# A change to a kernel

A Trainium2 kernel in raw Bass. Each change is traced through the code before it is run; then its result is given, and at the end why.

## The kernel

This version passes the check below. Parts that the changes do not touch are left out, as marked.

~~~python
from contextlib import ExitStack
import numpy as np
import concourse.bass as bass
from concourse import mybir
P = 128
D = 256
H = 4
C = D // H
KD = D // P
HV = C + 1
VALS = H * HV
BATCH = 16
ROWS = 32
RW = H * ROWS
# ... lines 15 to 19 left out
NODE_AHEAD = 5
# ... lines 21 to 23 left out
I32 = mybir.dt.int32
# ... lines 25 to 27 left out
class Shapes:
    def __init__(self, nodes, edges, attrs):
# ... lines 30 to 34 left out
        self.steps = -(-(self.full_tiles + self.blocks) // BATCH) * BATCH
        self.groups = -(-self.steps // P)
        self.table = self.groups * P
        self.batches = self.steps // BATCH
        self.ka = -(-attrs // 32) * 16
        assert nodes <= NOWHERE and self.blocks + 1 <= P
class Phase:
# ... lines 42 to 47 left out
    def sb(self, name, shape, dtype=F32):
        return self.stack.enter_context(self.nc.sbuf_tensor(f"{self.name}_{name}", shape, dtype))
    def psum(self, name):
        return self.stack.enter_context(self.nc.psum_tensor(f"{self.name}_{name}", [P, 512], F32))
    def sem(self, name):
        self.signals.append(self.nc.alloc_semaphore(name=f"{self.name}_{name}"))
        return self.signals[-1]
    def sems(self, name, n):
        return [self.sem(f"{name}{i}") for i in range(n)]
# ... lines 57 to 61 left out
def rows_of(table, index):
    return dict(in_=table, in_offset=bass.IndirectOffsetOnAxis(ap=index, axis=0))
class Numbers:
    def __init__(self, e, name, row, most):
        self.e, self.row, self.most = e, row, most
# ... lines 67 to 73 stand in the diff
    B1 = B + 1
    k = {}
    def sb(name, shape, dtype=F32):
        k[name] = keep.enter_context(nc.sbuf_tensor(name, shape, dtype))
        return k[name]
    ident = sb("ident", [P, P])
    iota = sb("iota", [P, P])
    own = sb("own", [P, 1])
# ... lines 82 to 93 stand in the diff
        below = ph.sb("below", [B1, s.tiles])
        bound = ph.sb("bound", [P, 1])
        step_no = ph.sb("step_no", [P, G])
        col = ph.sb("col", [B1, 4])
        tile_i = ph.sb("tile_i", [B1, 1], I32)
        cut_i = ph.sb("cut_i", [B1, P], I32)
# ... lines 100 to 102 left out
        part = ph.sb("part", [P, B1], I32)
# ... lines 104 to 113 left out
        before = ph.sb("before", [P, G])
        base = ph.sb("base", [P, G])
        tile_of = ph.sb("tile_of", [P, G], I32)
        dst_i = ph.sb("dst_i", [P, G, P], I32)
        src_i = ph.sb("src_i", [P, G, P], I32)
# ... lines 119 to 125 left out
        quads = ph.sb("quads", [1, 4, S])
        link = ph.sb("link", [1, S + 1])
        same = ph.sb("same", [1, S])
        link_pen = ph.sb("link_pen", [1, S + 1])
        single = ph.sb("single", [1, 2, S])
# ... lines 131 to 134 left out
        firsts_got, cut_got, rows_got = ph.sem("firsts_got"), ph.sem("cut_got"), ph.sems("rows_got", G)
        ident_made, counted_off, acc_clear = ph.sem("ident_made"), ph.sem("counted_off"), ph.sem("acc_clear")
        tiles_found, starts_made, starts_spread, reckoned = (
            ph.sem(n) for n in ("tiles_found", "starts_made", "starts_spread", "reckoned"))
        floated, located, penned, turn_done, src_taken, others_taken = (
            ph.sem(n) for n in ("floated", "located", "penned", "turn_done", "src_taken", "others_taken"))
        quad_set, quad_turned, quad_down, quad_stored, quads_got = (
            ph.sem(n) for n in ("quad_set", "quad_turned", "quad_down", "quad_stored", "quads_got"))
        linked, stored = ph.sem("linked"), ph.sem("stored")
        with nc.Block() as block:
            @block.sync
            def _(e):
                e.dma_start(firsts_i[:], t["dst_first"].to_broadcast([B1, s.tiles])).then_inc(firsts_got, 16)
# ... lines 148 to 155 left out
                e.dma_start(quads[:].rearrange("p a s -> p (a s)"),
                            quad_table.rearrange("a s -> (a s)").unsqueeze(0)).then_inc(quads_got, 16)
                e.wait_ge(linked, 6)
                e.dma_start(pens[:, 0:1].rearrange("s o -> o s"), link_pen[:, 0:S], allow_slow_non_contiguous=True).then_inc(stored, 16)
                e.dma_start(pens[:, P:P + 1].rearrange("s o -> o s"), link_pen[:, 1:S + 1],
                            allow_slow_non_contiguous=True).then_inc(stored, 16)
                e.wait_ge(linked, 9)
                e.dma_start(singles.unsqueeze(0), single[:]).then_inc(stored, 16)
                e.wait_ge(stored, 16 * (2 * G + 3))
            @block.gpsimd
            def _(e):
                e.iota(bound[:], pattern=[[0, 1]], base=0, channel_multiplier=P,
                       allow_small_or_imprecise_dtypes=True).then_inc(counted_off, 1)
                e.iota(step_no[:], pattern=[[P, G]], base=0, channel_multiplier=1,
                       allow_small_or_imprecise_dtypes=True).then_inc(counted_off, 1)
                e.iota(iota[:], pattern=[[1, P]], base=0, channel_multiplier=0,
# ... lines 172 to 177 stand in the diff
                                pattern=[[-1, P]], channel_multiplier=1).then_inc(ident_made, 1)
                e.wait_ge(tiles_found, 5)
                e.indirect_dma_start(out=cut_i[:], out_offset=None,
                                     **rows_of(t["dst_tiles"], tile_i[:, 0:1])).then_inc(cut_got, 16)
# ... lines 182 to 205 left out
                    e.transpose(turned[g % 2][:, P:2 * P], w[:, g, :], ident[:]).then_inc(turn_done, 1)
                e.wait_ge(quad_set, 2 * G + 2)
                e.transpose(quad_up[0:4 * G, 0:P], quad[:].rearrange("p a g -> p (a g)"), ident[:]).then_inc(quad_turned, 1)
            @block.vector
# ... lines 210 to 216 stand in the diff
                e.tensor_reduce(col[:, 0:1], below[:], AXIS.X, ALU.add).then_inc(tiles_found, 1)
                e.wait_ge(tiles_found, 3)
                e.tensor_scalar(col[:, 1:2], col[:, 0:1], -1.0, 0.0, ALU.add, ALU.max).then_inc(tiles_found, 1)
                e.wait_ge(tiles_found, 4)
# ... lines 221 to 228 left out
                e.scalar_tensor_tensor(start_wide[:], col[:, 1:2].to_broadcast([B1, P]), float(P),
                                       col[:, 2:3].to_broadcast([B1, P]), ALU.mult, ALU.add).then_inc(starts_made, 1)
# ... lines 231 to 239 left out
                e.tensor_scalar(part[:], begin[:], float(P - 1), None, ALU.add).then_inc(reckoned, 1)
# ... lines 241 to 248 left out
                e.tensor_tensor(count[:], count[:], shift[:], ALU.mult).then_inc(reckoned, 1)
# ... lines 250 to 255 left out
                e.memset(delta[:], float(2 * NOWHERE)).then_inc(reckoned, 1)
                e.wait_ge(reckoned, 14)
                e.tensor_tensor(delta[:, 0:B - 1], shift[:, 1:], shift[:, 0:B - 1], ALU.subtract).then_inc(reckoned, 1)
                e.tensor_tensor(past[:], upto[:].unsqueeze(1).to_broadcast([P, G, B]),
                                step_no[:].unsqueeze(2).to_broadcast([P, G, B]), ALU.is_le).then_inc(reckoned, 1)
                e.wait_ge(reckoned, 16)
                e.tensor_tensor(past_by[:], past[:], delta[:].unsqueeze(1).to_broadcast([P, G, B]), ALU.mult).then_inc(reckoned, 1)
# ... lines 263 to 267 left out
                e.tensor_scalar(tile_of[:], moved[:], float(s.tiles - 1), None, ALU.min).then_inc(reckoned, 1)
                e.tensor_scalar(quad[:, 3, :], moved[:], float(s.tiles - 1), None, ALU.min).then_inc(quad_set, 1)
                e.tensor_reduce(before[:], past[:], AXIS.X, ALU.add).then_inc(reckoned, 1)
                e.wait_ge(reckoned, 21)
                e.tensor_scalar(quad[:, 2, :], before[:], float(B - 1), None, ALU.min).then_inc(quad_set, 1)
                e.tensor_scalar(base[:], before[:], float(B - 1), float(-P), ALU.min, ALU.mult).then_inc(reckoned, 1)
                e.wait_ge(reckoned, 22)
                for g in range(G):
# ... lines 276 to 285 left out
                    e.tensor_scalar(pen[:, g, :], pen[:, g, :], -BIG, None, ALU.mult).then_inc(penned, 1)
# ... lines 287 to 292 left out
                e.tensor_tensor(same[:, 1:], quads[:, 2, 1:], quads[:, 2, 0:S - 1], ALU.is_equal).then_inc(linked, 1)
                e.wait_ge(linked, 2)
                e.tensor_tensor(link[:, 1:S], quads[:, 0, 1:], quads[:, 1, 0:S - 1], ALU.is_equal).then_inc(linked, 1)
                e.wait_ge(linked, 3)
                e.tensor_tensor(link[:, 1:S], link[:, 1:S], same[:, 1:], ALU.mult).then_inc(linked, 1)
                e.wait_ge(linked, 4)
                e.tensor_scalar(link_pen[:], link[:], -1.0, BIG, ALU.add, ALU.mult).then_inc(linked, 1)
                e.tensor_tensor(same[:], quads[:, 0, :], quads[:, 1, :], ALU.is_equal).then_inc(linked, 1)
                e.wait_ge(linked, 6)
                e.tensor_tensor(single[:, 0, :], same[:], link[:, 0:S], ALU.mult).then_inc(linked, 1)
                e.tensor_tensor(single[:, 1, :], same[:], link[:, 1:S + 1], ALU.mult).then_inc(linked, 1)
# ... lines 304 to 312 stand in the diff
                    e.wait_ge(turn_done, g + 1)
                    e.activation(local[:, g * P:(g + 1) * P], turned[g % 2][:, 0:P], ACT.Copy).then_inc(others_taken, 1)
                    e.activation(weight[:, g * P:(g + 1) * P], turned[g % 2][:, P:2 * P], ACT.Copy).then_inc(others_taken, 1)
    return k
class BlockProduct:
    def __init__(self, ph, s, cols, w, biases, table, psum):
# ... lines 319 to 322 left out
        self.bias = ph.sb("block_bias", [P, len(biases), D])
        self.rows = ph.sb("block_rows", [P, 2, D])
        self.cols_got, self.stored = ph.sems("block_cols_got", 2), ph.sems("block_stored", 2)
        self.w_got, self.bias_made, self.product_done, self.added = (
            ph.sem(n) for n in ("block_w_got", "block_bias_made", "block_product", "block_added"))
        self.due = {i: b for i in range(s.steps) for b in range(i * s.blocks // s.steps, (i + 1) * s.blocks // s.steps)}
    def load_weights(self, e):
        e.dma_start(self.w[:], self.w_table).then_inc(self.w_got, 16)
        for n, bias in enumerate(self.biases):
            e.dma_start(self.bias[:, n, :], bias.to_broadcast([P, D])).then_inc(self.w_got, 16)
        self.load(e, 0)
    def load(self, e, b):
        if b < self.s.blocks:
            if b >= 2:
                e.wait_ge(self.product_done, b - 1)
            e.dma_start(self.cols[:, b % 2, :, :], self.cols_table[:, :, b * P:(b + 1) * P]).then_inc(self.cols_got[b % 2], 16)
    def make_bias(self, e):
        e.wait_ge(self.w_got, 16 * (1 + len(self.biases)))
        for n in range(1, len(self.biases)):
            if n > 1:
                e.wait_ge(self.bias_made, n - 1)
            e.tensor_tensor(self.bias[:, 0, :], self.bias[:, 0, :], self.bias[:, n, :], ALU.add).then_inc(self.bias_made, 1)
    def multiply(self, e, b):
# ... lines 346 to 348 left out
        if b:
            e.wait_ge(self.added, b)
        e.matmul(self.psum, self.cols[:, b % 2, 0, :], self.w[:, 0, :], start=True, stop=False)
        e.matmul(self.psum, self.cols[:, b % 2, 1, :], self.w[:, 1, :], start=False, stop=True).then_inc(self.product_done, 1)
    def add(self, e, b):
# ... lines 354 to 358 left out
        e.tensor_tensor(self.rows[:, b % 2, :], self.psum, self.bias[:, 0, :], ALU.add).then_inc(self.added, 1)
    def store(self, e, b):
        e.wait_ge(self.added, b + 1)
# ... lines 362 to 365 left out
def edge_pass_weighted(nc, k, t, s, own_table):
    T, AHEAD, R, SUMS = s.steps, 8, 6, 4
    with Phase(nc, "e0") as ph:
        x = ph.sb("x", [P, AHEAD, D])
        mask = ph.sb("mask", [P, R, P])
        own = BlockProduct(ph, s, t["x_cols"], t["w1"], [t["b1"], t["b2"]], own_table, ph.psum("own")[:, 0:D])
        sums = [ph.psum(f"sum{u}") for u in range(SUMS)]
        x_got = ph.sems("x_got", AHEAD)
        masked, summed, added = ph.sem("masked"), ph.sem("summed"), ph.sem("added")
        acc = k["acc"]
        with nc.Block() as block:
# ... lines 377 to 385 left out
            def _(e):
                for i in range(T):
                    if i >= AHEAD:
                        e.wait_ge(summed, i - AHEAD + 1)
# ... lines 390 to 392 left out
            def _(e):
                for i in range(T):
# ... lines 395 to 397 left out
                    e.wait_ge(masked, i + 1)
                    if i >= SUMS:
                        e.wait_ge(added, i - SUMS + 1)
                    e.matmul(sums[i % SUMS][:, 0:D], mask[:, i % R, :], x[:, i % AHEAD, :],
                             start=True, stop=True).then_inc(summed, 1)
            @block.vector
            def _(e):
                where = Numbers(e, "e0_where", k["acc_row"], (s.blocks - 1) * VALS)
                own.make_bias(e)
                for i in range(T + 3):
                    if i < T:
                        if i >= R:
                            e.wait_ge(summed, i - R + 1)
                        e.tensor_scalar(mask[:, i % R, :], k["iota"][:], k["local"][:, i:i + 1], k["weight"][:, i:i + 1],
                                        ALU.is_equal, ALU.mult).then_inc(masked, 1)
                    n = i - 3
                    if n >= 0:
                        rows = acc[:, bass.ds(where.at(n), D)]
                        e.wait_ge(summed, n + 1)
                        if n:
                            e.wait_ge(added, n)
                        e.tensor_tensor(rows, rows, sums[n % SUMS][:, 0:D], ALU.add).then_inc(added, 1)
                    if i in own.due:
                        own.add(e, own.due[i])
class NodeTools:
    def __init__(self, ph, n):
# ... lines 424 to 428 left out
        self.eps_set, self.stats_done, self.spread_done, self.root_done, self.inverted, self.normal = (
            ph.sem(n) for n in ("eps_set", "stats_done", "spread_done", "root_done", "inverted", "normal"))
# ... lines 431 to 439 left out
    def root(self, e, b):
# ... lines 441 to 444 left out
        e.activation(self.rs[:, u:u + 1], self.mv[:, u, 1:2], ACT.Sqrt, bias=self.eps[:, 0:1]).then_inc(self.root_done, 1)
# ... lines 446 to 449 left out
    def normalize(self, e, b, out, x):
        u = b % self.n
        e.wait_ge(self.inverted, b + 1)
        e.tensor_scalar(out, x, self.mv[:, u, 0:1], self.rs[:, u:u + 1], ALU.subtract, ALU.mult).then_inc(self.normal, 1)
class Turn:
    def __init__(self, ph, k, name):
# ... lines 456 to 458 left out
        self.turned, self.copied = ph.sem(f"{name}_turned"), ph.sem(f"{name}_copied")
# ... lines 460 to 464 left out
    def copy(self, e, b):
        e.wait_ge(self.turned, b + 1)
        e.activation(self.cols[:, b % 2, :, :].rearrange("p a n -> p (a n)"), self.psum[:, 0:KD * P],
                     ACT.Copy).then_inc(self.copied, 1)
class Project:
    PARTS = (0, 2 * D), (2 * D, 3 * D)
    def __init__(self, ph, k, s, t, conv, turn, kv_table, cols_table):
# ... lines 472 to 474 left out
        self.bias = ph.sb("b_proj", [P, 3 * D])
# ... lines 476 to 478 left out
        self.w_got = ph.sem("proj_w_got")
        self.done, self.added = ph.sems("proj_done", 2), ph.sems("proj_added", 2)
    def load_weights(self, e):
        e.dma_start(self.w[:], self.w_table[:, :, 0:3 * D]).then_inc(self.w_got, 16)
        e.dma_start(self.bias[:], self.b_table[:, 0:3 * D].to_broadcast([P, 3 * D])).then_inc(self.w_got, 16)
# ... lines 484 to 491 left out
    def multiply(self, e, b):
# ... lines 493 to 495 left out
        for half, (lo, hi) in enumerate(self.PARTS):
            if b:
                e.wait_ge(self.added[half], b)
# ... lines 499 to 502 left out
    def add_bias(self, e, b, half):
# ... lines 504 to 507 left out
        if half == 0:
            if b >= 2:
                e.wait_ge(self.rows_stored[b % 2], 16 * (b // 2))
            e.tensor_tensor(self.rows[:, b % 2, :], self.psum[0][:], self.bias[:, lo:hi], ALU.add).then_inc(self.added[0], 1)
# ... lines 512 to 521 left out
def node_pass_resnorm(nc, k, t, s, own_table, x1_table, kv_table, cols_table):
    B = s.blocks
    acc = k["acc"]
    with Phase(nc, "n0") as ph:
# ... lines 526 to 528 left out
        own = ph.sb("own", [P, NODE_AHEAD, D])
# ... lines 530 to 538 left out
        w_got, y_done, lin_done, summed, leaked, squared, norm_done, floored, flipped, scaled, zeroed = (
# ... lines 540 to 543 left out
        with nc.Block() as block:
            @block.sync
            def _(e):
                def load(b):
                    u = b % NODE_AHEAD
                    if b >= NODE_AHEAD:
                        e.wait_ge(scaled, b - NODE_AHEAD + 1)
                    e.dma_start(x[:, u, :], t["x_rows"][b * P:(b + 1) * P, :]).then_inc(x_got[u], 16)
                    e.dma_start(own[:, u, :], own_table[b * P:(b + 1) * P, :]).then_inc(x_got[u], 16)
# ... lines 553 to 644 left out
            def _(e):
                for b in range(B + 2):
# ... lines 647 to 653 left out
                    if in_range(b - 1):
                        u = (b - 1) % 2
                        e.wait_ge(leaked, b)
                        e.activation(o[:, u, :], o2[:, u, :], ACT.Square, accum_out=ss[:, u:u + 1]).then_inc(squared, 1)
# ... lines 658 to 660 left out
class ConvRows:
    def __init__(self, ph, k, s, skip_table, n):
# ... lines 663 to 667 left out
        self.bounded, self.flipped, self.divided, self.added = (
            ph.sem(n) for n in ("bounded", "flipped", "divided", "added"))
    def sums(self, b):
        return self.k["acc"][:, b * VALS:(b + 1) * VALS].rearrange("p (h c) -> p h c", h=H)
    def load(self, e, b):
        u = b % NODE_AHEAD
        if b >= NODE_AHEAD:
            e.wait_ge(self.added, b - NODE_AHEAD + 1)
        e.dma_start(self.skip[:, u, :], self.skip_table[b * P:(b + 1) * P, :]).then_inc(self.skip_got[u], 16)
    def bound(self, e, b):
        if b >= self.n:
            e.wait_ge(self.divided, b - self.n + 1)
        e.tensor_scalar(self.rec[:, b % self.n, :], self.sums(b)[:, :, C], SUM_EPS, None, ALU.add).then_inc(self.bounded, 1)
# ... lines 681 to 684 left out
    def divide(self, e, b):
        u = b % self.n
        e.wait_ge(self.flipped, b + 1)
        e.tensor_tensor(self.rows[:, u, :].rearrange("p (h c) -> p h c", h=H), self.sums(b)[:, :, 0:C],
                        self.rec[:, u, :].unsqueeze(2).to_broadcast([P, H, C]), ALU.mult).then_inc(self.divided, 1)
    def add(self, e, b):
# ... lines 691 to 693 left out
        e.tensor_tensor(self.rows[:, u, :], self.rows[:, u, :], self.skip[:, v, :], ALU.add).then_inc(self.added, 1)
def node_pass_hidden(nc, k, t, s, skip_table, kv_table, cols_table):
    B = s.blocks
    with Phase(nc, "n1") as ph:
# ... lines 698 to 700 left out
        rectified, zeroed = ph.sem("rectified"), ph.sem("zeroed")
        rows = conv.rows
        with nc.Block() as block:
# ... lines 704 to 715 left out
            def _(e):
                for b in range(B):
                    e.wait_ge(conv.divided, b + 1)
                    e.memset(k["acc"][:, b * VALS:(b + 1) * VALS], 0.0).then_inc(zeroed, 1)
# ... lines 720 to 731 left out
            def _(e):
                def hidden(b):
# ... lines 734 to 739 left out
                    e.wait_ge(conv.added, b + 1)
# ... lines 741 to 753 left out
def node_pass_last(nc, k, t, s, skip_table, x1_table, out):
    B, N = s.blocks, 4
    with Phase(nc, "n2") as ph:
# ... lines 757 to 760 left out
        x1_got, out_stored, summed = ph.sems("x1_got", NODE_AHEAD), ph.sems("out_stored", N), ph.sem("summed")
        rows = conv.rows
        pairs = [[b for b in (first, first + 1) if b < B] for first in range(0, B, 2)]
        with nc.Block() as block:
            @block.sync
            def _(e):
                def load(b):
                    u = b % NODE_AHEAD
                    conv.load(e, b)
                    if b >= NODE_AHEAD:
                        e.wait_ge(summed, b - NODE_AHEAD + 1)
                    e.dma_start(x1[:, u, :], x1_table[b * P:(b + 1) * P, :]).then_inc(x1_got[u], 16)
                for b in range(NODE_AHEAD):
                    load(b)
                for pair in pairs:
# ... lines 776 to 779 left out
                    for b in pair:
                        if b + NODE_AHEAD < B:
                            load(b + NODE_AHEAD)
# ... lines 783 to 785 left out
            def _(e):
                def add_x1(b):
                    e.wait_ge(conv.added, b + 1)
                    e.wait_ge(x1_got[b % NODE_AHEAD], 16 * (b // NODE_AHEAD + 1))
                    e.tensor_tensor(rows[:, b % N, :], rows[:, b % N, :], x1[:, b % NODE_AHEAD, :], ALU.add).then_inc(summed, 1)
                def statistics(b):
                    e.wait_ge(summed, b + 1)
# ... lines 793 to 820 left out
                        tools.spread(e, b)
            @block.scalar
            def _(e):
                for b in range(B):
# ... lines 825 to 832 stand in the diff
    with Phase(nc, name) as ph:
# ... lines 834 to 843 stand in the diff
        ex = ph.sb("ex", [P, 2, H, ROWS])
        pe_e = [ph.psum("e0"), ph.psum("e1")]
        pe_q = [ph.psum("q0"), ph.psum("q1")]
        sums = [ph.psum("sum0"), ph.psum("sum1")]
        back, small = ph.psum("back"), ph.psum("small")
        cols, w_skip, b_skip, skip_table = skip_of
        skip = BlockProduct(ph, s, cols, w_skip, [b_skip], skip_table, back[:, 2 * P:2 * P + D])
        flat = small[:, 2 * RW:2 * RW + P]
        factor = small[:, 3 * RW:3 * RW + H]
        pen = ph.sb("pen", [P, 2, P + 1])
        lr = ph.sb("lr", [P, 2, P])
        fw = ph.sb("fw", [P, P])
        mx = ph.sb("mx", [P, P])
        ends = ph.sb("ends", [P, 2])
        over = ph.sb("over", [1, 2, 2, RW])
        row_f = ph.sb("row_f", [1, RW])
        row_b = ph.sb("row_b", [1, RW])
        out_f = ph.sb("out_f", [1, RW + 2])
        out_b = ph.sb("out_b", [1, RW + 2])
        old = ph.sb("old", [1, H])
        scale = ph.sb("scale", [1, 2, H])
        rescale = ph.sb("rescale", [P, H])
# ... lines 866 to 873 stand in the diff
        exp_done, edge_rows, back_done, ex_done = (ph.sem(n) for n in ("exp_done", "edge_rows", "back_done", "ex_done"))
        drop_done, scale_done, history, drop_set = (ph.sem(n) for n in ("drop_done", "scale_done", "history", "drop_set"))
        factor_done, factor_set, rescaled = ph.sem("factor_done"), ph.sem("factor_set"), ph.sem("rescaled")
# ... lines 877 to 883 stand in the diff
                e.wait_ge(skip.added, done)
        def by_head(row):
            return row.rearrange("p (h r) -> p h r", h=H)[:, :, 1:1 + BATCH]
        END = T + LAG + 3
        with nc.Block() as block:
            @block.sync
            def _(e):
                tile = Numbers(e, f"{name}_tile", k["tile_row"], s.tiles - 1)
                def load_attrs(i):
                    n = tile.at(i)
                    if i >= NE:
                        e.wait_ge(e_done, i - NE + 1)
                    e.dma_start(ea[:, i % NE, :], t["attr_tiles"][bass.ds(n, 1), :, :].rearrange("o k c -> (o k) c")
                                ).then_inc(ea_got[i % NE], 16)
                def load_spots(c):
                    if c >= 2:
                        e.wait_ge(picked, (c - 1) * CH // QUAD)
                    e.dma_start(spots[:, c % 2, :], locals16[c * CH:(c + 1) * CH, :].rearrange("s c -> (s c)").unsqueeze(0)
                                .to_broadcast([P, CH * P])).then_inc(spots_got[c % 2], 16)
                def load_runs(j):
# ... lines 904 to 907 left out
                    for h in range(H):
                        e.dma_start(pen[ROWS * h + 1:ROWS * h + 1 + BATCH, j % 2, :],
                                    pens[j * BATCH:(j + 1) * BATCH, 0:P + 1]).then_inc(runs_got[j % 2], 16)
                    for way in range(2):
                        e.dma_start(by_head(over[:, j % 2, way, :]),
                                    singles[way:way + 1, j * BATCH:(j + 1) * BATCH].unsqueeze(1)
                                    .to_broadcast([1, H, BATCH])).then_inc(runs_got[j % 2], 16)
# ... lines 915 to 920 left out
                for i in range(T):
                    if i + NE - 1 < T:
                        load_attrs(i + NE - 1)
                    if i % CH == 4 and i // CH >= 1 and i // CH + 1 < T // CH:
                        load_spots(i // CH + 1)
                    if i % BATCH == 0:
                        load_runs(i // BATCH)
                    if i in skip.due:
                        skip.load(e, skip.due[i] + 1)
                        skip.store(e, skip.due[i])
# ... lines 931 to 941 stand in the diff
            @block.tensor
            def _(e):
                chosen = Numbers(e, f"{name}_chosen", k["q_row"], (s.blocks - 1) * D)
# ... lines 945 to 951 stand in the diff
                def query(i):
                    rows = k["q"][:, bass.ds(chosen.at(i), D)]
                    e.wait_ge(picked, i // QUAD + 1)
                    if i >= 2:
                        e.wait_ge(dots_done, i - 1)
                    c, at = i // QUAD % 2, i % QUAD * P
                    e.matmul(pe_q[i % 2][:, 0:D], pick[:, c, at:at + P], rows, start=True, stop=True).then_inc(q_done, 1)
                def softmax(j, step, i):
                    if step == 0:
                        e.wait_ge(dots_done, (j + 1) * BATCH)
                        if j:
                            e.wait_ge(lr_done, j)
                            e.wait_ge(history, j)
                        if j >= 2:
                            e.wait_ge(factor_set, j - 1)
                        e.transpose(flat, logit[:, j % 2, :, :].rearrange("p h r -> p (h r)"), ident[:]).then_inc(flat_done, 1)
                    elif step == 2:
                        e.wait_ge(mx_inner, j + 1)
                        e.transpose(small[0:1, 0:RW], mx[:, P - 1:P], ident[:])
                        e.transpose(small[0:1, RW:2 * RW], mx[:, 0:1], ident[:]).then_inc(ends_up, 1)
                    elif step == 4:
                        e.wait_ge(outs_done, j + 1)
                        if j:
                            e.wait_ge(ex_done, j)
                        skips_added(e, i)
                        e.transpose(back[:, P:P + 1], out_f[0:1, 0:RW], ident[0:1, 0:1])
                        e.transpose(back[:, P + 1:P + 2], out_b[0:1, 1:1 + RW], ident[0:1, 0:1]).then_inc(across, 1)
                    elif step == 6:
                        e.wait_ge(mx_done, j + 1)
                        e.transpose(small[0:1, 0:RW], mx[:, 0:1], ident[:])
                        e.transpose(small[0:1, RW:2 * RW], mx[:, P - 1:P], ident[:]).then_inc(edge_rows, 1)
                    elif step == 7:
                        e.wait_ge(exp_done, j + 1)
                        e.wait_ge(ends_down, j + 1)
                        skips_added(e, i)
                        e.transpose(back[:, 0:P], lr[:, j % 2, :], ident[:]).then_inc(back_done, 1)
                def sum_up(n):
                    j = n // BATCH
                    e.wait_ge(masked, n + 1)
                    if n % BATCH == 0 and j:
                        e.wait_ge(drop_set, j)
                        e.wait_ge(history, j + 1)
                        e.matmul(factor, mask[0:1, n % R, :], scale[0:1, j % 2, :], start=True, stop=True).then_inc(factor_done, 1)
                    e.wait_ge(weighed, n + 1)
                    if n >= 2:
                        e.wait_ge(added, n - 1)
                    e.matmul(sums[n % 2][:, 0:VALS], mask[:, n % R, :], vals[:, n % R, :],
                             start=True, stop=True).then_inc(summed, 1)
                e.wait_ge(w_got, 16)
                edge_product(0)
                query(0)
                for i in range(END):
                    if i + 1 < T:
# ... lines 1005 to 1014 stand in the diff
                        softmax(j, step, i)
                    if 0 <= i - LAG - 1 < T:
                        sum_up(i - LAG - 1)
            @block.vector
            def _(e):
                where = Numbers(e, f"{name}_where", k["acc_row"], (s.blocks - 1) * VALS)
                e.memset(logit[:], 0.0).then_inc(cleared, 1)
                e.memset(pen[:], 0.0).then_inc(cleared, 1)
                for row in (over, row_f, row_b, out_f, out_b, old):
                    e.memset(row[:], -BIG).then_inc(cleared, 1)
# ... lines 1025 to 1054 stand in the diff
                    return e.tensor_tensor_scan(fw[:], pen[:, j % 2, 0:P], lr[:, j % 2, :], initial, ALU.add, ALU.max)
                def backward(j, initial):
                    return e.tensor_tensor_scan(mx[:, ::-1], pen[:, j % 2, 1:P + 1][:, ::-1], fw[:, ::-1], initial,
                                                ALU.add, ALU.max)
                def softmax(j, step):
                    if step == 1:
# ... lines 1061 to 1070 left out
                    elif step == 3:
                        e.wait_ge(ends_up, j + 1)
                        if j:
                            e.wait_ge(outs_done, j)
                            e.wait_ge(across, j)
                            e.wait_ge(history, j)
                        e.tensor_copy(by_head(row_f[:]), by_head(small[0:1, 0:RW])).then_inc(rows_in, 1)
                        e.tensor_copy(by_head(row_b[:]), by_head(small[0:1, RW:2 * RW])).then_inc(rows_in, 1)
                        e.wait_ge(rows_in, 2 * j + 2)
                        e.tensor_tensor_scan(out_f[:, 1:1 + RW], over[:, j % 2, 0, :], row_f[:], -BIG, ALU.add, ALU.max)
                        e.tensor_tensor_scan(out_b[:, 0:RW][:, ::-1], over[:, j % 2, 1, :][:, ::-1], row_b[:, ::-1], -BIG,
                                             ALU.add, ALU.max).then_inc(outs_done, 1)
                    elif step == 5:
                        e.wait_ge(across, j + 1)
                        e.tensor_copy(ends[:], back[:, P:P + 2]).then_inc(ends_down, 1)
                        e.wait_ge(ends_down, j + 1)
# ... lines 1087 to 1091 left out
                    elif step == 6:
                        e.wait_ge(mx_done, j + 1)
                        e.tensor_tensor(lr[:, j % 2, :], lr[:, j % 2, :], mx[:], ALU.subtract).then_inc(less_max, 1)
                    elif step == 7:
                        first = small[0:1, 0:RW].rearrange("p (h r) -> p h r", h=H)[:, :, 1]
                        final = small[0:1, RW:2 * RW].rearrange("p (h r) -> p h r", h=H)[:, :, BATCH]
                        e.wait_ge(edge_rows, j + 1)
                        if j:
                            e.wait_ge(history, j)
                        if j >= 3:
                            e.wait_ge(factor_done, j - 2)
                        e.tensor_tensor(scale[:, j % 2, :], old[:], first, ALU.subtract).then_inc(drop_done, 1)
                        e.wait_ge(drop_done, 2 * j + 1)
                        e.tensor_scalar(scale[:, j % 2, :], scale[:, j % 2, :], k["goes_on"][:, j:j + 1], None,
                                        ALU.mult).then_inc(drop_done, 1)
# ... lines 1107 to 1117 stand in the diff
                def add_sums(n):
                    j = n // BATCH
                    rows = acc[:, bass.ds(where.at(n), VALS)]
                    if n:
                        e.wait_ge(added, n)
                    if n % BATCH == 0 and j:
                        e.wait_ge(factor_done, j)
                        e.tensor_scalar(rescale[:], factor, 1.0, None, ALU.add).then_inc(factor_set, 1)
                        e.wait_ge(factor_set, j)
                        by_node = rows.rearrange("p (h c) -> p h c", h=H)
                        e.tensor_tensor(by_node, by_node, rescale[:].unsqueeze(2).to_broadcast([P, H, HV]),
                                        ALU.mult).then_inc(rescaled, 1)
# ... lines 1130 to 1139 stand in the diff
                        add_sums(i - LAG - 2)
                    if i in skip.due:
                        skip.add(e, skip.due[i])
                    j, step = step_at(i)
# ... lines 1144 to 1150 stand in the diff
                    j, step = step_at(i)
                    if step == 0:
                        e.wait_ge(flat_done, j + 1)
                        if j >= 2:
                            e.wait_ge(back_done, j - 1)
                        e.activation(lr[:, j % 2, :], flat, ACT.Copy, scale=1.0 / float(np.sqrt(C))).then_inc(lr_done, 1)
                    elif step == 6:
                        e.wait_ge(less_max, j + 1)
                        e.activation(lr[:, j % 2, :], lr[:, j % 2, :], ACT.Exp).then_inc(exp_done, 1)
                    elif step == 7:
                        e.wait_ge(back_done, j + 1)
                        if j >= 2:
                            e.wait_ge(weighed, (j - 1) * BATCH)
                        e.activation(ex[:, j % 2, :, :].rearrange("p h r -> p (h r)"), back[:, 0:P],
                                     ACT.Copy).then_inc(ex_done, 1)
                        e.wait_ge(drop_done, 2 * j + 2)
                        e.activation(scale[:, j % 2, :], scale[:, j % 2, :], ACT.Exp).then_inc(scale_done, 1)
# ... lines 1168 to 1178 stand in the diff
    def scratch(name, shape, dtype=F32):
        return nc.dram_tensor(name, shape, dtype, kind="Internal").ap()
    own, x1 = scratch("own_rows", [s.rows, D]), scratch("x1_rows", [s.rows, D])
    kv = [scratch(f"kv{c}", [s.rows, 2 * D]) for c in (1, 2)]
# ... lines 1183 to 1187 left out
    with ExitStack() as keep:
        k = tables(nc, keep, t, s, pens, locals16, singles)
        edge_pass_weighted(nc, k, t, s, own)
        node_pass_resnorm(nc, k, t, s, own, x1, kv[0], cols[0])
        edge_pass_attention(nc, "e1", k, t, s, t["w_edge1"], kv[0], pens, locals16, singles, skip_of[0])
        node_pass_hidden(nc, k, t, s, skip[0], kv[1], cols[1])
        edge_pass_attention(nc, "e2", k, t, s, t["w_edge2"], kv[1], pens, locals16, singles, skip_of[1])
        node_pass_last(nc, k, t, s, skip[1], x1, out)
def lay_out(x, src, dst, edge_attr_194, edge_weight, L0_gnn_W1, L0_gnn_b1, L0_gnn_W2, L0_gnn_b2, **conv):
# ... lines 1197 to 1209 left out
    attr = np.zeros((2 * s.ka, s.tiles * P), edge_attr_194.dtype)
    attr[:f, 0:e] = edge_attr_194.T
    t = {
# ... lines 1213 to 1217 left out
        "x_cols": halves(x_rows.T, P),
        "attr_tiles": attr.reshape(2, s.ka, s.tiles, P).transpose(2, 1, 0, 3).reshape(s.tiles, s.ka, 2 * P),
        "w1": halves(L0_gnn_W1.T, P), "w2": halves(L0_gnn_W2.T, P),
# ... lines 1221 to 1239 left out
~~~

## The check

Each version is built for the chip and then run in the instruction-level simulator with its race detector on. The run must end, and the outputs must be finite and agree with the reference within bounds. A version can fail by a data race, a semaphore race, a deadlock, NaN or inf, wrong values, a read of memory that it has not written, or a refusal by the build. The simulator fills memory that was never written with NaN and refuses most reads of bytes that still belong to an earlier tile. The race detector takes semaphore waits and drains, with what follows from them, as order. Queue order serves between TensorE's matmuls and transposes, except in the row-tile case below; on another engine it does not order a compute instruction's write after an earlier compute instruction's read, whatever the distance. It also counts as data races, when nothing orders them, two engines on one PSUM bank and 32-partition quadrant, reads included; two matmuls from different row tiles of one tiling mode into one bank and quadrant; and two Pool instructions in which different Q7 cores both read or both write the same 16 partitions, the cores being counted from each operand's start partition. A wait on an engine's compute instruction covers its earlier compute instructions. Most reads of SBUF or PSUM bytes last written under another tensor's name are refused, padding included.

## Change 1, to the kernel above

~~~diff
--- before.py
+++ after.py
@@ -67,7 +67,7 @@
         self.regs = [e.alloc_register(name=f"{name}{n}") for n in range(4)]
     def at(self, i):
         if i % 4 == 0:
-            self.e.load(self.regs, self.row[0:1, i:i + 4])
+            self.e.load(self.regs, self.row[:, i:i + 4])
         return self.e.snap(self.regs[i % 4], min_val=0, max_val=self.most)
 def tables(nc, keep, t, s, pens, locals16, singles):
     G, B, S = s.groups, s.blocks, s.table
@@ -82,12 +82,13 @@
     src = sb("src", [P, S], I32)
     local = sb("local", [P, S])
     weight = sb("weight", [P, S])
-    tile_row = sb("tile_row", [1, S], I32)
-    acc_row = sb("acc_row", [1, S], I32)
-    q_row = sb("q_row", [1, S], I32)
+    numbers = keep.enter_context(nc.sbuf_tensor("numbers", [65, S], I32))
+    tile_row, acc_row, q_row = (numbers[at:at + 1, :] for at in (0, 32, 64))
+    k.update(tile_row=tile_row, acc_row=acc_row, q_row=q_row)
     goes_on = sb("goes_on", [1, s.batches])
     acc = sb("acc", [P, B * VALS])
     sb("q", [P, B * D])
+    one = sb("one", [P, 1])
     with Phase(nc, "setup") as ph:
         firsts_i = ph.sb("firsts_i", [B1, s.tiles], I32)
         firsts = ph.sb("firsts", [B1, s.tiles])
@@ -172,6 +173,7 @@
                        allow_small_or_imprecise_dtypes=True).then_inc(counted_off, 1)
                 e.iota(own[:], pattern=[[0, 1]], base=0, channel_multiplier=1,
                        allow_small_or_imprecise_dtypes=True).then_inc(counted_off, 1)
+                e.memset(one[:], 1.0).then_inc(counted_off, 1)
                 e.memset(ident[:], 0.0).then_inc(ident_made, 1)
                 e.wait_ge(ident_made, 1)
                 e.affine_select(out=ident[:], in_=ident[:], compare_op=ALU.not_equal, fill=1.0, base=0,
@@ -210,7 +212,7 @@
             def _(e):
                 e.wait_ge(firsts_got, 16)
                 e.tensor_copy(firsts[:], firsts_i[:]).then_inc(tiles_found, 1)
-                e.wait_ge(counted_off, 4)
+                e.wait_ge(counted_off, 5)
                 e.wait_ge(tiles_found, 1)
                 e.tensor_scalar(below[:], firsts[:], bound[0:B1, 0:1], None, ALU.is_lt).then_inc(tiles_found, 1)
                 e.wait_ge(tiles_found, 2)
@@ -304,9 +306,9 @@
                 e.wait_ge(linked, 8)
                 e.tensor_scalar(single[:], single[:], -1.0, BIG, ALU.add, ALU.mult).then_inc(linked, 1)
                 e.tensor_copy(goes_on[:], link[:, 0:s.steps].rearrange("p (j n) -> p j n", n=BATCH)[:, :, 0])
-                e.tensor_copy(tile_row[:], quads[:, 3, :])
-                e.tensor_scalar(acc_row[:], quads[:, 2, :], float(VALS), None, ALU.mult)
-                e.tensor_scalar(q_row[:], quads[:, 2, :], float(D), None, ALU.mult)
+                e.tensor_copy(tile_row, quads[:, 3, :])
+                e.tensor_scalar(acc_row, quads[:, 2, :], float(VALS), None, ALU.mult)
+                e.tensor_scalar(q_row, quads[:, 2, :], float(D), None, ALU.mult)
             @block.scalar
             def _(e):
                 for g in range(G):
@@ -825,8 +827,8 @@
                     tools.root(e, b)
 def edge_pass_attention(nc, name, k, t, s, w_edge, kv_rows, pens, locals16, singles, skip_of):
     CH, QUAD = 8, 4
-    STEPS = 9
-    LAG = BATCH + STEPS
+    PACE = 2
+    LAG = BATCH + 8 * PACE
     NV, NG, NE, R = LAG + 4, 6, 6, 4
     T, batches = s.steps, s.batches
     ident, acc = k["ident"], k["acc"]
@@ -834,10 +836,10 @@
         we = ph.sb("we", [s.ka, 2, D])
         ea = ph.sb("ea", [s.ka, NE, 2 * P])
         kv = ph.sb("kv", [P, NG, 2 * D])
-        kj = ph.sb("kj", [P, 2, D])
-        vj = ph.sb("vj", [P, NV, H, HV])
+        kvj = ph.sb("kvj", [P, 2 + NV, H, HV])
         vals = ph.sb("vals", [P, R, VALS])
         mask = ph.sb("mask", [P, R, P])
+        apart = ph.sb("apart", [P, 2, P])
         spots = ph.sb("spots", [P, 2, CH * P], BF16)
         pick = ph.sb("pick", [P, 2, QUAD * P])
         logit = ph.sb("logit", [P, 2, H, ROWS])
@@ -866,8 +868,8 @@
         kv_got, ea_got, runs_got, spots_got = (
             ph.sems("kv_got", NG), ph.sems("ea_got", NE), ph.sems("runs_got", 2), ph.sems("spots_got", 2))
         w_got, cleared, ones_set = ph.sem("w_got"), ph.sem("cleared"), ph.sem("ones_set")
-        e_done, q_done, kj_done, vj_done, dots_done, picked = (
-            ph.sem(n) for n in ("e_done", "q_done", "kj_done", "vj_done", "dots_done", "picked"))
+        e_done, q_done, kvj_done, dots_done, picked, apart_done = (
+            ph.sem(n) for n in ("e_done", "q_done", "kvj_done", "dots_done", "picked", "apart_done"))
         flat_done, lr_done, fw_done, mx_inner = (ph.sem(n) for n in ("flat_done", "lr_done", "fw_done", "mx_inner"))
         ends_up, rows_in, outs_done = (ph.sem(n) for n in ("ends_up", "rows_in", "outs_done"))
         across, ends_down, mx_done, less_max = (ph.sem(n) for n in ("across", "ends_down", "mx_done", "less_max"))
@@ -877,7 +879,7 @@
         masked, weighed, summed, added = ph.sem("masked"), ph.sem("weighed"), ph.sem("summed"), ph.sem("added")
         def step_at(i):
             j, step = i // BATCH - 1, i % BATCH
-            return (j, step) if 0 <= j < batches and step < 8 else (None, None)
+            return (j, step // PACE) if 0 <= j < batches and step % PACE == 0 else (None, None)
         def skips_added(e, i):
             done = sum(at <= i for at in skip.due)
             if done:
@@ -931,11 +933,19 @@
                 skip.all_stored(e)
             @block.gpsimd
             def _(e):
-                e.memset(vj[:], 1.0).then_inc(ones_set, 1)
+                def pick_rows(c):
+                    e.wait_ge(spots_got[c // 2 % 2], 16 * (c // 4 + 1))
+                    if c >= 2:
+                        e.wait_ge(q_done, (c - 1) * QUAD)
+                    e.tensor_scalar(pick[:, c % 2, :], spots[:, c // 2 % 2, c % 2 * QUAD * P:(c % 2 + 1) * QUAD * P],
+                                    k["own"][:, 0:1], None, ALU.is_equal).then_inc(picked, 1)
+                e.memset(kvj[:], 1.0).then_inc(ones_set, 1)
                 for i in range(T):
                     u = i % NG
+                    if i % QUAD == 2:
+                        pick_rows(i // QUAD)
                     if i >= NG:
-                        e.wait_ge(vj_done, i - NG + 1)
+                        e.wait_ge(kvj_done, i - NG + 1)
                     e.indirect_dma_start(out=kv[:, u, :], out_offset=None,
                                          **rows_of(kv_rows, k["src"][:, i:i + 1])).then_inc(kv_got[u], 16)
                 e.wait_ge(ones_set, 1)
@@ -945,7 +955,7 @@
                 def edge_product(i):
                     e.wait_ge(ea_got[i % NE], 16 * (i // NE + 1))
                     if i >= 2:
-                        e.wait_ge(vj_done, i - 1)
+                        e.wait_ge(kvj_done, i - 1)
                     e.matmul(pe_e[i % 2][:, 0:D], ea[:, i % NE, 0:P], we[:, 0, :], start=True, stop=False)
                     e.matmul(pe_e[i % 2][:, 0:D], ea[:, i % NE, P:2 * P], we[:, 1, :],
                              start=False, stop=True).then_inc(e_done, 1)
@@ -1005,10 +1015,11 @@
                         edge_product(i + 1)
                         query(i + 1)
                     if i in skip.due:
-                        if i >= BATCH + 8:
-                            e.wait_ge(ex_done, min((i - 8) // BATCH, batches))
-                        if i >= BATCH + 6:
-                            e.wait_ge(ends_down, min((i - 6) // BATCH, batches))
+                        last, before = 7 * PACE + 1, 5 * PACE + 1
+                        if i >= BATCH + last:
+                            e.wait_ge(ex_done, min((i - last) // BATCH, batches))
+                        if i >= BATCH + before:
+                            e.wait_ge(ends_down, min((i - before) // BATCH, batches))
                         skip.multiply(e, skip.due[i])
                     j, step = step_at(i)
                     if j is not None:
@@ -1025,30 +1036,27 @@
                 e.wait_ge(cleared, 8)
                 e.wait_ge(ones_set, 1)
                 skip.make_bias(e)
-                def pick_rows(c):
-                    e.wait_ge(spots_got[c // 2 % 2], 16 * (c // 4 + 1))
-                    if c >= 2:
-                        e.wait_ge(q_done, (c - 1) * QUAD)
-                    e.tensor_scalar(pick[:, c % 2, :], spots[:, c // 2 % 2, c % 2 * QUAD * P:(c % 2 + 1) * QUAD * P],
-                                    k["own"][:, 0:1], None, ALU.is_equal).then_inc(picked, 1)
                 def logits(i):
                     j, r = i // BATCH, i % BATCH + 1
                     e.wait_ge(kv_got[i % NG], 16 * (i // NG + 1))
                     e.wait_ge(e_done, i + 1)
                     if i >= 2:
                         e.wait_ge(dots_done, i - 1)
-                    e.tensor_tensor(kj[:, i % 2, :], kv[:, i % NG, 0:D], pe_e[i % 2][:, 0:D], ALU.add).then_inc(kj_done, 1)
                     if i >= NV:
                         e.wait_ge(weighed, i - NV + 1)
-                    e.tensor_tensor(vj[:, i % NV, :, 0:C], kv[:, i % NG, D:].rearrange("p (h c) -> p h c", h=H),
-                                    pe_e[i % 2][:, 0:D].rearrange("p (h c) -> p h c", h=H), ALU.add).then_inc(vj_done, 1)
-                    e.wait_ge(kj_done, i + 1)
+                    ka, va = i % 2, 2 + i % NV
+                    by_head_kv = "p t (h c) -> p t h c"
+                    e.tensor_tensor(kvj[:, ka:va + 1:va - ka, :, 0:C],
+                                    kv[:, i % NG, :].rearrange("p (t d) -> p t d", t=2).rearrange(by_head_kv, h=H),
+                                    pe_e[i % 2][:, 0:D].unsqueeze(1).to_broadcast([P, 2, D]).rearrange(by_head_kv, h=H),
+                                    ALU.add).then_inc(kvj_done, 1)
+                    e.wait_ge(kvj_done, i + 1)
                     e.wait_ge(q_done, i + 1)
                     if j >= 2:
                         e.wait_ge(flat_done, j - 1)
                     for h in range(H):
                         hs = slice(h * C, h * C + C)
-                        dot = e.tensor_tensor_reduce(kj[:, i % 2, hs], kj[:, i % 2, hs], pe_q[i % 2][:, hs], 1.0, 0.0,
+                        dot = e.tensor_tensor_reduce(kvj[:, ka, h, 0:C], kvj[:, ka, h, 0:C], pe_q[i % 2][:, hs], 1.0, 0.0,
                                                      ALU.mult, ALU.add, logit[:, j % 2, h, r:r + 1])
                     dot.then_inc(dots_done, 1)
                 def forward(j, initial):
@@ -1107,11 +1115,8 @@
                         e.tensor_copy(old[:], final)
                         e.wait_ge(outs_done, j + 1)
                         e.tensor_copy(row_f[:].rearrange("p (h r) -> p h r", h=H)[:, :, 0], final).then_inc(history, 1)
-                def make_mask(n):
+                def drop_less_one(n):
                     j = n // BATCH
-                    if n >= R:
-                        e.wait_ge(summed, n - R + 1)
-                    e.tensor_scalar(mask[:, n % R, :], k["iota"][:], k["local"][:, n:n + 1], None, ALU.is_equal).then_inc(masked, 1)
                     if n % BATCH == 0 and j:
                         e.wait_ge(scale_done, j + 1)
                         e.tensor_scalar(scale[:, j % 2, :], scale[:, j % 2, :], -1.0, None, ALU.add).then_inc(drop_set, 1)
@@ -1130,10 +1135,7 @@
                         e.wait_ge(rescaled, j)
                     e.wait_ge(summed, n + 1)
                     e.tensor_tensor(rows, rows, sums[n % 2][:, 0:VALS], ALU.add).then_inc(added, 1)
-                pick_rows(0)
                 for i in range(END):
-                    if i % QUAD == 1 and i // QUAD + 1 < T // QUAD:
-                        pick_rows(i // QUAD + 1)
                     if i < T:
                         logits(i)
                     if 0 <= i - LAG - 2 < T:
@@ -1144,7 +1146,7 @@
                     if j is not None:
                         softmax(j, step)
                     if 0 <= i - LAG < T:
-                        make_mask(i - LAG)
+                        drop_less_one(i - LAG)
             @block.scalar
             def _(e):
                 for i in range(END):
@@ -1168,11 +1170,18 @@
                     n = i - LAG
                     if 0 <= n < T:
                         b, r = n // BATCH, n % BATCH + 1
-                        e.wait_ge(ex_done, b + 1)
+                        if n >= 2:
+                            e.wait_ge(masked, n - 1)
+                        e.activation(apart[:, n % 2, :], k["iota"][:], ACT.Square, bias=k["local"][:, n:n + 1],
+                                     scale=-1.0).then_inc(apart_done, 1)
+                        e.wait_ge(apart_done, n + 1)
                         if n >= R:
                             e.wait_ge(summed, n - R + 1)
+                        e.activation(mask[:, n % R, :], apart[:, n % 2, :], ACT.Relu, bias=k["one"][:, 0:1],
+                                     scale=-1.0).then_inc(masked, 1)
+                        e.wait_ge(ex_done, b + 1)
                         for h in range(H):
-                            by_weight = e.activation(vals[:, n % R, h * HV:(h + 1) * HV], vj[:, n % NV, h, :], ACT.Copy,
+                            by_weight = e.activation(vals[:, n % R, h * HV:(h + 1) * HV], kvj[:, 2 + n % NV, h, :], ACT.Copy,
                                                      scale=ex[:, b % 2, h, r:r + 1])
                         by_weight.then_inc(weighed, 1)
 def build(nc, t, s, out):
~~~

### Trace

1. Hunks in order.
 - `Numbers.at` slices `self.row[:, i:i + 4]`.
 - Three `[1, S]` tables become rows 0, 32 and 64 of `numbers`; new `one [P, 1]`.
 - Pool memset of `one` raises `counted_off` to 5; the Vector wait goes 4 to 5. Table writers lose `[:]`.
 - `STEPS` gives way to `PACE = 2`, so `LAG` goes 25 to 32, and `NV` 29 to 36.
 - `kj` and `vj` merge into `kvj [P, 38, H, HV]`; `apart [P, 2, P]` is added. `kvj_done` replaces two semaphores.
 - `step_at` runs step s at offset 2s.
 - `pick_rows` moves from Vector to Pool.
 - `edge_product` waits on `kvj_done`. The skip waits get new offsets.
 - `logits` uses one add for both halves. `make_mask` leaves Vector, which keeps `drop_less_one`. ScalarE builds the mask from Square and Relu.

2. `numbers`: who writes each row before the first `at`? `e.tensor_copy(tile_row, quads[:, 3, :])` and the two `tensor_scalar` lines write rows 0, 32, 64, and only those rows are loaded. Starts 0, 32 and 64 each begin a quadrant, and each instruction has one tensor input. The readers sit in later Blocks, as before. Per partition, `numbers` costs S*4 bytes where three tables cost three times that. Closed.

3. `one`: written by Pool in the setup Block, and `e.wait_ge(counted_off, 5)` on Vector covers it. Its reader is ScalarE in a later phase. Pool's other writers of `counted_off` precede it. Nothing open.

4. Merged add: does `kvj[:, ka:va + 1:va - ka, :, 0:C]` pick exactly two slots? i = 0: `0:3:2` gives 0, 2. i = 1: `1:4:2` gives 1, 3. i = 35: `1:38:36` gives 1, 37. i = 36: `0:3:2` again. NV = 36 is even, so va and ka share parity and the step is at least 2. The pattern has three free dims; the Trainium skill's scalar-operand page on VectorE names three 3-D patterns for tensor_tensor, which fits with partitions held apart. The inputs are one SBUF and one PSUM tensor. The largest step is 36 * 260 = 9360 elements, inside 16 bits.
 Reuse: the K slot is freed by `e.wait_ge(dots_done, i - 1)`, the V slot by `e.wait_ge(weighed, i - NV + 1)`. At i = 36 the latter asks for weighed 1, produced in ScalarE trip 32. The ones column is set by the Pool memset behind `ones_set`, and the add leaves column C alone. This place holds.

5. `pick_rows` on Pool: can it starve PE? Trip i = 2 makes chunk 0 after gathers 0 and 1, neither of which waits on kvj. For chunk c at trip 4c + 2, the latest gather issued is 4c + 1, which needs `kvj_done` 4c - 4, that is logits(4c - 5), served by chunk c - 2. The q_done wait asks for 4(c - 1), also chunk c - 2 and older. No cycle. The operands are SBUF, as Pool requires, and `picked` still has one writer.

6. ScalarE mask: Square(-iota + local) is d squared, Relu(1 - d squared) is 1 at d = 0 and 0 at any other integer. `apart` reuse: at n = 2, `e.wait_ge(masked, 1)` covers mask 0's read of slot 0. `e.wait_ge(apart_done, n + 1)` orders the read-back. The mask slot waits for `summed` n - 3; the factor matmul reading the same slot precedes that matmul on PE. Values and order hold.

7. The slower softmax and the new LAG: where do fixed trip distances matter? Step s of batch j runs at trip 16(j + 1) + 2s, so step 7 is at 16j + 30. Batch j's first weighing, n = 16j, is at trip 16j + 32, after ex is made. `drop_less_one(16j)` on Vector is also at 16j + 32, after scale_done at 16j + 30. The skip waits: at i = 31, `min((31 - 15) // 16, batches)` is 1, made at trip 30; at i = 27 ends_down 1, made at trip 26. These are consistent.

8. Does any PE softmax wait depend on a later PE trip? Step 0 has
 `if j >= 2: e.wait_ge(factor_set, j - 1)`, before `e.transpose(flat, ...)`.
 `factor_set` has one printed incrementer, in `add_sums`: `e.tensor_scalar(rescale[:], factor, 1.0, None, ALU.add).then_inc(factor_set, 1)`, at n % 16 == 0 with j at least 1. Count j - 1 therefore comes from n = 16(j - 1). It first waits `e.wait_ge(factor_done, j)` with that batch's number, and `factor_done` comes from PE's `sum_up` of the same n.
 PE issues `sum_up(i - LAG - 1)`, so n = 16(j - 1) is at trip 16j - 16 + 33 = 16j + 17. Step 0 of batch j is at trip 16j + 16.
 For j = 2: PE reaches trip 48, `softmax(2, 0, 48)`, and waits for factor_set 1. That needs factor_done 1 from `sum_up(16)`, at PE trip 49. PE cannot pass its own wait.

9. Checking the old distance: LAG 25 put `sum_up(16)` at trip 42 and Vector's `add_sums(16)` at trip 43, both before trip 48. With LAG 32 they are 49 and 50. The order within a trip does not help: `softmax(j, step, i)` stands before `sum_up`, and the needed call is a whole trip later. The matmul stream is in program order, and the wait sits on its queue.

10. Do others stop too? Vector in trip 49 runs `add_sums(15)`, which needs summed 16 from `sum_up(15)` at PE trip 48, after the stuck wait. So Vector stops there, and Pool, ScalarE and Sync follow. No other engine can raise `factor_set`.

11. Does batch 2 exist? It needs T of at least 48. The draw sizes are not printed. The code guards cases for `j >= 2` and `j >= 3`, and groups steps by 128, which suggests more than three batches; with only one or two the wait would never be reached.

12. Weighing: the operands, slots and masks in steps 2 to 6 close, and no race was met on the way. The wait in step 8 is a certain cycle once a third batch exists, on every schedule. The forecast is a hang in the first attention pass, with PE at trip 48 waiting for `factor_set`.

Verdict before the run: it deadlocks (chance of passing: 4 in 100).

### Result

The version deadlocked.

~~~text
DeadlockException: Deadlock detected!
simulate(): machine quiescent with 7 timeline(s) still parked — deadlock:
  Core 0: DVE waits for PE, PE waits for DVE.
  Core 0: DVE is stuck at I-139259 (FusedRegOps, just before kernel.py:1137): e1_summed (Sem157) is 15 and must be >= 16. PE I-33023 (Matmult, kernel.py:1008) would add 1, but comes 2 instructions after I-33019, where PE is stuck; 816 more instructions would add to it.
  Core 0: PE is stuck at I-33019 (Matmult, kernel.py:977): e1_factor_set (Sem153) is 0 and must be >= 1. DVE I-48855 (TensorScalarPtr, kernel.py:1130) would add 1, but comes 17 instructions after I-139259, where DVE is stuck; 50 more instructions would add to it.
  Core 0: PL is stuck at I-28565 (RegisterMove, just before kernel.py:949): e1_kvj_done (Sem129) is 50 and must be >= 51. DVE I-48842 (TensorTensor, kernel.py:1049) would add 1, but comes 4 instructions after I-139259, where DVE is stuck; 781 more instructions would add to it.
  Core 0: SP is stuck at I-21185 (DMACopy, kernel.py:364): e1_block_added (Sem107) is 2 and must be >= 3. DVE I-48867 (TensorTensor, kernel.py:361) would add 1, but comes 23 instructions after I-139259, where DVE is stuck; 46 more instructions would add to it.
  Core 0: ACT is stuck at I-68238 (EventSemaphore, just before kernel.py:1158): e1_flat_done (Sem133) is 2 and must be >= 3. PE I-33019 (Matmult, kernel.py:977) would add 1, but PE is stuck at it; 49 more instructions would add to it.
~~~

## Trying a fix

Step 8 found it: PE at kernel.py:977 is `softmax(2, 0, 48)`, with `e1_factor_set` 0 and 1 needed. That increment needs `sum_up(16)` at PE trip 49. DVE's `e1_summed` 15 of 16 is `add_sums(15)`, as in step 10. The wait belongs before step 2's writes.

~~~diff
--- before.py
+++ after.py
@@ -973,9 +973,9 @@
                             e.wait_ge(lr_done, j)
                             e.wait_ge(history, j)
-                        if j >= 2:
-                            e.wait_ge(factor_set, j - 1)
                         e.transpose(flat, logit[:, j % 2, :, :].rearrange("p h r -> p (h r)"), ident[:]).then_inc(flat_done, 1)
                     elif step == 2:
                         e.wait_ge(mx_inner, j + 1)
+                        if j >= 2:
+                            e.wait_ge(factor_set, j - 1)
                         e.transpose(small[0:1, 0:RW], mx[:, P - 1:P], ident[:])
                         e.transpose(small[0:1, RW:2 * RW], mx[:, 0:1], ident[:]).then_inc(ends_up, 1)
~~~

`factor_set` j - 1 comes at Vector trip 16j + 18, before PE's step 2 at 16j + 20. Step 0 follows the previous batch's step 2, which already covers `factor_set` j - 2. The factor matmul shares `small` with ScalarE's read of `flat`, but its `masked` wait counts an activation queued after that read. The remaining risk is a race the hang hid, in the strided `kvj` add or in left-out lines. Chance of passing: 85 in 100.

The patched version passed the check.

The pass confirms that moving the `factor_set` wait to step 2 breaks the cycle and that step 0 does not need it; the patched version was not run on a chip. This cures the fault and gives up no part of the change. The moved wait is likely redundant behind `mx_inner`, whose increment is left out: Vector runs `add_sums` before step 1 in that trip. No run tested the removal from step 0 without the added wait in step 2.

## Why change 1 failed

The rule comes from the code and the message: a wait that only a later instruction of the same in-order stream can lead to never ends. Before the change, `LAG` 25 put `sum_up(16)` in PE trip 42, six trips before the wait. A chip would hang too (not run); the hang page of the Trainium skill lists unsatisfiable semaphore waits as a cause.

The trace in hindsight. The forecast was right. Step 8 decided it, and step 10 named the DVE stop that the message shows: 15 + 34 = 49 for `add_sums(15)`, 15 + 33 = 48 for `sum_up(15)`. `e1_kvj_done` at 50 agrees with `logits(49)` done.

Step 11 rested on unprinted sizes, with its "more than three batches" only suggested. The message settles it: `e1_flat_done` is 2, with one increment parked and 49 more to come, which makes 52 batches.

The failing run could not test steps 2 to 6 beyond the stop. The patched version keeps those lines and passes, so no second fault was hidden there from this check. Step 8 stopped at the cycle and did not ask which write the wait had to guard; `factor` is read a few trips into batch `j`, so the guard is due before the next write to `small` after that.

To carry over. When a pipeline's lag or the spacing of its steps is changed, recompute the trip of every cross-stage wait on an engine against the trip in which that same engine issues the work leading to the increment. A guard on a shared PSUM bank that was met at the old lag can become a wait on the engine's own future.
